# A change to a kernel

A Trainium2 kernel in raw Bass. Each change is traced through the code before it is run; then its result is given, and at the end why.

## The inputs

From the reference program:

~~~python
kernel_name = 'mk_adaln_d1_jaxref_r4_48d38d'
~~~

The reference program's inputs, by name, type and shape:

~~~text
L0_attn_x: float32 [4, 1024, 256]
L0_attn_w_qkv: float32 [768, 256]
L0_attn_b_qkv: float32 [768]
L0_attn_w_o: float32 [256, 256]
L0_attn_b_o: float32 [256]
L0_ffn_gate_weight: float32 [32, 256]
L0_ffn_e_score_correction_bias: float32 [32]
L0_ffn_experts_gate_up: float32 [32, 256, 256]
L0_ffn_experts_down: float32 [32, 256, 128]
L0_ffn_shared_gate_w: float32 [256, 256]
L0_ffn_shared_up_w: float32 [256, 256]
L0_ffn_shared_down_w: float32 [256, 256]
L0_c: float32 [4, 256]
L0_wmod: float32 [256, 1536]
~~~

## The kernel

This version passes the check below. Parts that the changes do not touch are left out, as marked.

~~~python
import itertools
from contextlib import ExitStack
import concourse.bass as bass
from concourse import mybir
from concourse.alu_op_type import AluOpType as ALU
ACT = mybir.ActivationFunctionType
F32 = mybir.dt.float32
BF16 = mybir.dt.bfloat16
I32 = mybir.dt.int32
AX = mybir.AxisListType
P = 128
B, S, D = 4, 1024, 256
H, HD = 16, 16
# ... lines 14 to 17 left out
CPB = S // CH
LN_EPS = 1e-5
HG = 4
NG = H // HG
KT = S // P
HALF = P // 2
TERMS = 3
QROWS = TERMS * HD
# ... lines 26 to 28 left out
E, TOPK = 32, 6
# ... lines 30 to 34 left out
WORD = 4
EBITS = 5
TILES = -(-((T * TOPK + E * (HALF - 1)) // HALF) // 2)
MIXED = E // 2
WHOLE = TILES - MIXED
CAP = T + P
LIST_ROWS = E * CAP + E * P
# ... lines 42 to 69 left out
SURE = 104
class Env:
    pass
def wait(eng, sem, value):
    if not isinstance(value, int) or value > 0:
        eng.wait_ge(sem, value)
class Chain:
    def __init__(self, eng, sem, base=0):
        self.eng, self.sem, self.count, self.links = eng, sem, base, 0
    def link(self, instruction):
# ... lines 80 to 82 left out
        self.eng.wait_ge(self.sem, self.count)
# ... lines 84 to 86 left out
    def ready(self):
        self.eng.wait_ge(self.sem, self.count)
# ... lines 89 to 105 left out
def load_group(sp, env, b, g, first=0, end=LOADS):
    n = 0
    for r in range(TERMS):
        for q_or_k, (rows, parts) in enumerate((((env.qa, env.qb), Q_PART), ((env.ka, env.kb), K_PART))):
            for x in range(2):
                for to, part in zip(rows, parts):
                    at = HALF * x + HD * r
                    of = ((g % 2) * HG + x * (HG // 2)) * HD
                    if first <= n < end:
                        sp.dma_start(
                            to[g][at:at + HD],
                            env.qk_parts[q_or_k, part[r], b, g // 2, of:of + HG // 2 * HD, :]
                            .rearrange("(h d) t -> d h t", d=HD)).then_inc(env.loaded[g], 16)
                    n += 1
    if first <= n < end:
# ... lines 121 to 123 left out
def projection_phase(nc, env):
# ... lines 125 to 130 left out
    with ExitStack() as ctx:
# ... lines 132 to 151 left out
        psT = ctx.enter_context(nc.psum_tensor("psT", [P, KC, CH], F32))
        psQK = ctx.enter_context(nc.psum_tensor("psQK", [P, QKT, CH], F32))
# ... lines 154 to 169 left out
        def _(sp):
# ... lines 171 to 173 left out
            def store(c):
                b, u = divmod(c, CPB)
# ... lines 176 to 199 left out
            at = QROWS
            sp.wait_ge(env.key_ones, 1)
            sp.dma_start(env.ka[0][HALF + at:HALF + at + 1], env.ka[0][at + 8:at + 9]).then_inc(ones_in, 16)
            for h in range(1, NG):
                sp.dma_start(env.ka[h][at:at + HALF + 1:HALF], env.ka[0][at + 8:at + 10]).then_inc(ones_in, 16)
# ... lines 205 to 344 left out
        def _(act):
# ... lines 346 to 357 left out
            def first(c, j):
# ... lines 359 to 364 left out
            def second(c, j):
# ... lines 366 to 371 left out
            def chunk(c):
                first(c, 0)
                second(c, 0)
                first(c, 1)
# ... lines 376 to 380 left out
                second(c, 1)
                if c + 2 < NCH:
                    deviation(c + 2)
                first(c, 2)
                first(c, 3)
                second(c, 2)
                second(c, 3)
# ... lines 388 to 397 left out
        def _(pe):
# ... lines 399 to 419 left out
            def modulation():
                pe.wait_ge(scalar_ok, 1)
                pe.wait_ge(wmod_c_in, 16)
                for n in range(2):
                    for m in range(KC):
                        for k in range(KC):
                            at = (n * KC + m) * B
                            last = nc.tensor.matmul(psQK[:, 0, at:at + B],
                                                    wmod_c[:, k, n * D + m * P:n * D + m * P + P], scT[:, k],
                                                    start=(k == 0), stop=(k == KC - 1))
                last.then_inc(product_ok, 1)
            def rows_modulation():
                pe.wait_ge(wmod_r_in, 16)
                pe.wait_ge(modulated, KC * NCH)
                for k in range(KC):
                    for n in range(4):
                        last = nc.tensor.matmul(psT[row_of[n], 0, 0:D], scT[:, k], wmod_r[:, k, n * D:(n + 1) * D],
                                                start=(k == 0), stop=(k == KC - 1))
                last.then_inc(product_ok, 1)
# ... lines 439 to 464 left out
class Ring:
    def __init__(self, pieces, total):
# ... lines 467 to 476 left out
        for step in range(STEPS * B * NG):
            c, w = divmod(step, WINDOW)
# ... lines 479 to 486 left out
def project_half(pe, env, c, half, to):
    if half == 0:
# ... lines 489 to 491 left out
    for i in range(TPC // 2):
        at = (half * TPC // 2 + i) * P
        for m in range(KC):
            mm = env.nc.tensor.matmul(out[:, i], env.vals[:, m, at:at + P], env.wo_g[:, m], start=(m == 0),
# ... lines 496 to 511 left out
def place(pe, env, c, to):
# ... lines 513 to 522 left out
def turned_out(act, env, c, k, of):
# ... lines 524 to 526 left out
    env.nc.scalar.activation(env.h2T_of(c)[:, k], of, ACT.Copy).then_inc(env.h2T_ok, 1)
def half_scores(act, env, c, of):
    act.wait_ge(env.gated, c + 1)
    wait(act, env.bent_turned, c)
    env.nc.scalar.activation(env.bent[:], of[:, 0:TPC * E], ACT.Tanh, scale=0.5).then_inc(env.bent_ok, 1)
def route_part(dve, env, chain, c, d, of):
# ... lines 533 to 541 left out
    def largest(of, width, top=env.top):
        for i in range(TPC):
            ins = v.max(top[:, i], of[:, i, 0:width])
        return ins
    def strike(of, keys, left):
        for i in range(TPC):
            ins = v.match_replace(left[:, i], keys[:, i], of[:, i], STRUCK)
        return ins
    if c < LAST and (d == VALUES or 56 <= d < 70 or d in (100, 104, 107, 109, 117, 118)):
        pass
# ... lines 552 to 558 left out
    elif d in (48, 52):
        half = (d - 48) // 4
        dve.wait_ge(env.projected, 2 * c + half + 1)
        dve.wait_ge(env.biased, c + 1)
        pair = slice(half * TPC // 2, (half + 1) * TPC // 2)
        v.tensor_tensor(env.x2[:, TPC * c + 2 * half:TPC * c + 2 * half + 2], of.rearrange("p (i d) -> p i d", i=2),
# ... lines 565 to 597 left out
    elif 61 <= d < 61 + 3 * ROUNDS:
        n, part = divmod(d - 61, 3)
# ... lines 600 to 647 left out
    elif c < LAST and d == 116:
        dve.wait_ge(env.placed, c + 1)
        wait(dve, env.placed_read, c)
        v.tensor_tensor(env.slot[:], of[:, 0:TPC * E].rearrange("p (i e) -> p i e", i=TPC),
                        bc(env.following[:, c % 2].unsqueeze(1), TPC, E), ALU.add).then_inc(env.picked, 1)
        v.tensor_tensor(env.following[:, (c + 1) % 2], of[:, TPC * E:(TPC + 1) * E], env.following[:, c % 2], ALU.add
# ... lines 654 to 710 left out
    elif d == 116:
        dve.wait_ge(env.placed, c + 1)
        wait(dve, env.placed_read, c)
        then(v.tensor_tensor(env.slot[:], of[:, 0:TPC * E].rearrange("p (i e) -> p i e", i=TPC),
                             bc(env.following[:, c % 2].unsqueeze(1), TPC, E), ALU.add))
        v.tensor_tensor(env.following[:, (c + 1) % 2], of[:, TPC * E:(TPC + 1) * E], env.following[:, c % 2], ALU.add
# ... lines 717 to 727 left out
def attention_phase(nc, env, block):
# ... lines 729 to 735 left out
    with ExitStack() as ctx:
# ... lines 737 to 766 left out
        def piece_at(n):
            n, x = divmod(n, 2)
            n, kh = divmod(n, 2)
            n, qt = divmod(n, KT // QH)
            qh, h = divmod(n, PAIRS)
            return x, h, qh, qt, kh
        def chunk_at(step):
            c, w = divmod(step, WINDOW)
# ... lines 775 to 784 left out
        def pieces_for(step):
            return divmod(4 * (step + AHEAD + KT), PIECES)
        @block.sync
        def _(sp):
# ... lines 789 to 791 left out
            def load_max(k):
                group, qh = divmod(k, QH)
# ... lines 794 to 801 left out
            def store(group):
                b, g = divmod(group, NG)
                sp.wait_ge(o_read, QH * (group + 1))
                for j in range(HG):
                    at = 2 * HD * j
                    sp.dma_start(env.den_d[b, g, j], o_sb[at + HD:at + HD + 1]).then_inc(den_stored, 16)
                for j in range(HG):
                    at = 2 * HD * j
                    sp.dma_start(env.o_d[b, g * HG + j].rearrange("m d r a -> d m (r a)"),
                                 o_sb[at:at + HD].rearrange("d (m r) a -> d m (r a)", m=KC)).then_inc(o_stored, 16)
# ... lines 812 to 814 left out
            def store_inverse(group):
                b, g = divmod(group, NG)
                sp.wait_ge(divided, group + 1)
                u, half = divmod(g, NG // CPB)
                sp.dma_start(env.inv_d[b, u, :, half * HG:(half + 1) * HG].rearrange("r j a -> j r a"), inverse[:]
# ... lines 820 to 823 left out
            def load_values(c, to, of):
                b, u = divmod(c, CPB)
                for m in range(KC):
                    sp.dma_start(
                        to[:, m].rearrange("p (h a) -> p h a", h=H // CPB),
                        of[b, u * H // CPB:(u + 1) * H // CPB].rearrange("h m d r a -> m (d r) h a")[m]
                        ).then_inc(env.vals_in, 16)
            def load_inverse(c):
                b, u = divmod(c, CPB)
# ... lines 833 to 848 left out
            def load_constants():
                for to, of in ((env.wo, env.woT), (env.gate_w, env.gateT), (env.wsg, env.wsgT), (env.wsd, env.wsdT)):
                    sp.dma_start(to[:], of.rearrange("(k p) n -> p k n", p=P)).then_inc(const_in, 16)
# ... lines 852 to 868 left out
            for group in range(NGR):
                c = group // 2 - 1
                if group:
                    finish_values(group - 1)
                    b, g = divmod(group - 1, NG)
# ... lines 874 to 893 left out
        def _(pool):
# ... lines 895 to 925 left out
            for k in range(WORD):
                g.memset(env.shift_w[:, k:k + 1], float(1 << (EBITS * k))).then_inc(env.consts, 1)
            g.memset(env.second[:], float(MIXED)).then_inc(env.consts, 1)
# ... lines 929 to 931 left out
            g.affine_select(out=env.second[:], in_=env.second[:], compare_op=ALU.is_gt, fill=0.0,
                            base=P + 2 - WORD - TILES, pattern=[[1, WORD]], channel_multiplier=1).then_inc(env.consts, 1)
            pool.wait_ge(env.consts, CONSTS - 1)
            g.tensor_tensor(env.tile_no[:, 1], env.tile_no[:, 1], env.second[:], ALU.subtract).then_inc(env.consts, 1)
# ... lines 936 to 1070 left out
        def _(dve):
# ... lines 1072 to 1119 left out
            for step in range(-AHEAD, ALL):
                group, first = pieces_for(step)
                for n in range(4):
                    beside(step, n)
                    if group < NGR:
                        piece_maximum(group, first + n)
                if group < NGR and (first + 4) % HALF_PIECES == 0:
                    finish(QH * group + first // HALF_PIECES)
            env.divide_last = lambda: divide(NGR - 1)
        @block.scalar
        def _(act):
# ... lines 1131 to 1147 left out
            for step in range(ALL):
# ... lines 1149 to 1155 left out
                group, s = divmod(step, STEPS)
# ... lines 1157 to 1162 left out
        def _(pe):
            def bank_free(user):
# ... lines 1165 to 1168 left out
                if before is None:
# ... lines 1170 to 1191 left out
            def scores(step, g, s, pair):
                wait(pe, exp_ok, 2 * (step - 1) + pair + 1)
                qh, kt = s // KT, s % KT
                for q, k, rows in ((qa, ka, QROWS + 1), (qb, kb, QROWS)):
                    for x in (0, 1) if pair == 0 else (1, 0):
                        part = slice(HALF * x, HALF * x + rows)
                        mm = nc.tensor.matmul(psE[:, pair, x], k[g][part, pair, kt * P:(kt + 1) * P],
                                              q[g][part, pair, qh * 512:(qh + 1) * 512], start=(q is qa),
                                              stop=(q is qb))
                mm.then_inc(scored, 1)
            def weighted_values(step):
                group, s = divmod(step, STEPS)
# ... lines 1204 to 1207 left out
                for h in range(HG):
                    x, pair = divmod(h, PAIRS)
# ... lines 1210 to 1212 left out
            def route_products(step):
# ... lines 1214 to 1224 left out
                elif w == PLACE:
                    place(pe, env, c, to)
# ... lines 1227 to 1230 left out
            for step in range(ALL):
                group, s = divmod(step, STEPS)
# ... lines 1233 to 1235 left out
                to, first = pieces_for(step)
                if to < NGR and first == 0:
                    pe.wait_ge(loaded[to % NG], 16 * LOADS * (to // NG + 1))
                scores(step, g, s, 0)
                if to < NGR:
                    piece(to, first)
                scores(step, g, s, 1)
                if to < NGR:
                    piece(to, first + 1)
                at_once = step >= WINDOW and step % WINDOW == GATE
                if at_once and to < NGR:
                    piece(to, first + 2)
# ... lines 1248 to 1251 left out
                elif to < NGR:
                    piece(to, first + 2)
                if to < NGR:
                    piece(to, first + 3)
# ... lines 1256 to 1258 left out
def load_gate_up(sp, env, first, end):
    sp.dma_start(env.gu_w[:, first:end], env.guT[first:end].rearrange("e (k p) n -> p e k n", p=P)).then_inc(env.gu_in, 16)
def numbers_in(eng, regs, of, top):
    eng.reg_load(regs, of)
    return [eng.snap(reg, min_val=0, max_val=top) for reg in regs]
def pad(eng, env, end):
    eng.dma_start(env.lists[bass.ds(end, HALF)], env.pad_row[0:HALF]).then_inc(env.pads_out, 16)
def scatter_chunk(nc, env, c, first=0, end=TPC * TOPK):
    for n in range(first, end):
        i, j = divmod(n, TOPK)
        nc.gpsimd.indirect_dma_start(
            env.lists[:, :], bass.IndirectOffsetOnAxis(ap=env.slot6_of(c)[:, i, j:j + 1], axis=0),
            env.rows_of(c)[:, i, :], None).then_inc(env.scattered[c % CPB], 16)
def closing_phase(nc, env, block):
# ... lines 1273 to 1278 left out
    with ExitStack() as ctx:
# ... lines 1280 to 1288 left out
        begun = env.chosen[:, 0:2]
# ... lines 1290 to 1304 left out
        env.kept = env.bent[:, 0:WORD + 1]
# ... lines 1306 to 1321 left out
        def _(sp):
# ... lines 1323 to 1325 left out
            for e in range(0, E, DOWN_PART):
                sp.dma_start(env.down_w[:, e:e + DOWN_PART], env.downT[e:e + DOWN_PART].rearrange("e p n -> p e n")
# ... lines 1328 to 1333 left out
        def _(act):
# ... lines 1335 to 1358 left out
            for half in range(2):
                act.dma_start(tiles[0:1, half * P:min((half + 1) * P, WHOLE)], table[0:min(P, WHOLE - half * P), half]
# ... lines 1361 to 1365 left out
        def _(dve):
# ... lines 1367 to 1388 left out
            def part(d, of=None):
                route_part(dve, env, steps, LAST, d, of)
# ... lines 1391 to 1403 left out
            def sure_tiles():
# ... lines 1405 to 1410 left out
                link(v.tensor_scalar(sure_cum[:], sure_cum[:], float(SURE), None, ALU.min))
# ... lines 1412 to 1415 left out
                v.tensor_scalar(tile_w[:], env.tile_no[:], float(SURE), -float(E), ALU.is_ge, ALU.mult)
# ... lines 1417 to 1458 left out
            link(v.tensor_tensor_scan(need_cum[:], env.ones_e[:], need_f[:], float(SURE), ALU.mult, ALU.add))
            v.tensor_tensor(total[:], need_cum[:], need_f[:], ALU.subtract)
            link(passed(past_rest, need_cum))
            link(v.tensor_tensor(begun, bc(total[:].unsqueeze(1), 2, E), bc(env.tile_no[:, :, WORD - 1:WORD], 2, E),
# ... lines 1463 to 1465 left out
            link(v.tensor_tensor(begun, past_rest[:, :, WORD - 1], begun, ALU.subtract))
            v.tensor_tensor(tile_e[:], tile_e[:], tile_w[:], ALU.add)
            link(v.tensor_tensor(rest_n[:, :, 1], begun, bc(sure[:].unsqueeze(1), 2, E), ALU.mult))
# ... lines 1469 to 1477 left out
            v.tensor_copy(env.kept[:, 0:WORD], tile_e[:, 1])
            link(v.tensor_copy(env.kept[:, WORD:WORD + 1], tile_r[:, 1:2]))
# ... lines 1480 to 1486 left out
        def _(pe):
            t_ = nc.tensor
            def shared_in(n, m, side):
# ... lines 1490 to 1494 left out
                done, kind = divmod(2 * (SC * n + m) + side - BANKS, 2)
# ... lines 1496 to 1525 left out
            for half in range(2):
                project_half(pe, env, LAST, half, psT[:, half])
# ... lines 1528 to 1541 left out
            place(pe, env, LAST, psGP[:])
# ... lines 1543 to 1548 left out
def expert_phase(nc, env, block):
    DEEP = 8
    HALVES = DEEP // 2
# ... lines 1552 to 1556 left out
    SPAIRS = SURE // 2
    ROUND = SURE // DEEP
    STEPS = TILES + 3
    UPPER = slice(WHOLE - P, P)
    ROWS = P - UPPER.start
    with ExitStack() as ctx:
        def sb(name, shape, dt=F32):
            return ctx.enter_context(nc.sbuf_tensor(name, shape, dt))
        gu_w = env.gu_w
        down_w = env.down_w
        place = env.wo_g[0:1].rearrange("o k d -> o (k d)").bitcast(I32).rearrange("o (t n) -> o t n", n=2)
        even = place.rearrange("o (p j) n -> o p (j n)", j=2)
# ... lines 1569 to 1574 left out
        weights = env.h2T[:]
# ... lines 1576 to 1581 left out
        (weights_ok, x_done, x_ok, dest_ok, gu_done, silu_ok, act_ok, a_done, a_ok, y_done, y_ok,
         marked) = (env.sem("ex_" + n) for n in (
            "weights_ok", "x_done", "x_ok", "dest_ok", "gu_done", "silu_ok", "act_ok", "a_done", "a_ok",
            "y_done", "y_ok", "marked"))
        rows_in, scattered = ([env.sem(f"ex_{n}{u}") for u in range(DEEP)] for n in ("rows_in", "scattered"))
        down_ok, mixed_ok = env.sem("ex_down_ok"), env.sem("ex_mixed_ok")
        downs = xT[:, :, D:2 * D]
        small = env.bent[UPPER]
        kept_e, kept_r = small[:, 0:WORD], small[:, WORD:WORD + 1]
        slot_no, half_e, half_w = (small[:, WORD * n:WORD * (n + 1)] for n in range(2, 5))
        half_r, whole_c, whole_r = (small[:, WORD * 5 + n:WORD * 5 + n + 1] for n in range(3))
        mixed_table = small[:, WORD * 6:WORD * 6 + 2].bitcast(I32)
        half_at, half_f, half_cum, half_now = (env.sfc[UPPER, n] for n in range(4))
        half_past = env.rank[UPPER]
        need_i, half_i = (env.unmasked[UPPER, n, 0:E].bitcast(I32) for n in range(2))
        env.landed = scattered
        env.x_ok, env.act_ok, env.a_ok, env.y_ok = x_ok, act_ok, a_ok, y_ok
        env.x_done, env.dest_ok = x_done, dest_ok
        def over_pairs(eng, pairs):
            for p in range(HALVES):
                pairs(p, p)
            with eng.Fori(1, ROUND) as i:
                for v in range(HALVES):
                    pairs(HALVES * i + v, v)
        def over_tiles(eng, body, passing):
            for u in range(DEEP):
                body(SURE + u, u)
                if u < 2:
                    passing(u)
            eng.wait_ge(env.table_out, 16 * 3)
            with eng.Fori(ROUND + 1, WHOLE // DEEP) as i:
                for u in range(DEEP):
                    body(DEEP * i + u, u)
            for s in range(WHOLE, STEPS):
                body(s, s % DEEP)
        def mixed(t):
            return isinstance(t, int) and t >= WHOLE
        def parts(t):
            return [slice(0, HALF), slice(HALF, P)] if mixed(t) else [slice(0, P)]
        def exists(t):
# ... lines 1622 to 1629 stand in the diff
            singly = 16 * ROUND * (u % 2)
            if mixed(t):
                eng.wait_ge(rows_in[u], 16 * (WHOLE // DEEP + 2 * ((t - WHOLE) // DEEP + 1)) - singly)
            elif isinstance(t, int):
                eng.wait_ge(rows_in[u], 16 * (t // DEEP + 1) - singly)
            else:
                eng.wait_ge(rows_in[u], (t - u) * (16 // DEEP) + 16 - singly)
        def wait_pair_rows(eng, p, v):
# ... lines 1638 to 1670 stand in the diff
            half_at = [sp.alloc_register(f"half_at{n}") for n in range(DEEP)]
            pad_at = [sp.alloc_register(f"pad_at{n}") for n in range(FIRST_PADS)]
            def pad_ends(first, n):
                return numbers_in(sp, pad_at[:n], env.pad_slot[0:1, bass.ds(first, n)], LIST_ROWS - HALF)
            def pair_of_tiles(t, u, row):
                wait(sp, x_done, t - DEEP + 2)
                wait(sp, dest_ok, t - DEEP + 2)
                sp.dma_start(pair_rows[u // 2], env.lists[bass.ds(row, 2 * P)].rearrange("(j p) n -> p j n", p=P)
                             ).then_inc(rows_in[u], 16)
            def pairs_of_round(i, pads=()):
                first = numbers_in(sp, at[:HALVES], even[0:1, bass.ds(HALVES * i, HALVES), 0], LIST_ROWS - 2 * P)
                for v in range(HALVES):
                    if isinstance(i, int) and i == 0 and 2 * v == TPC:
                        sp.wait_ge(env.closing_gu_done, 2 * 2 * (env.closing_chunks - 1))
                    pair_of_tiles(DEEP * i + 2 * v, 2 * v, first[v])
                    if v < len(pads):
                        pad(sp, env, pads[v])
            def tile(t, u, row):
                sp.wait_ge(x_done, t - DEEP + 1)
                sp.wait_ge(dest_ok, t - DEEP + 1)
                sp.dma_start(rows[u], env.lists[bass.ds(row, P)]).then_inc(rows_in[u], 16)
            def half_tiles(t, u, *both):
                sp.wait_ge(x_done, t - DEEP + 1)
                sp.wait_ge(dest_ok, t - DEEP + 1)
                for half, row in enumerate(both):
                    sp.dma_start(rows[u][half * HALF:(half + 1) * HALF], env.lists[bass.ds(row, HALF)]
                                 ).then_inc(rows_in[u], 16)
            sp.wait_ge(env.pads_known, 1)
            for end in pad_ends(0, FIRST_PADS):
                pad(sp, env, end)
            sp.wait_ge(env.table_out, 16 * 2)
            for u in range(CPB):
                sp.wait_ge(env.scattered[u], 16 * TPC * TOPK * ((LAST - u + CPB - 1) // CPB))
            pairs_of_round(0)
            for end in pad_ends(FIRST_PADS, ODD_PADS):
                pad(sp, env, end)
            with sp.Fori(1, 1 + PAD_ROUNDS) as i:
                pairs_of_round(i, pad_ends(PADS * i + (FIRST_PADS + ODD_PADS - PADS), PADS))
            with sp.Fori(1 + PAD_ROUNDS, ROUND) as i:
                pairs_of_round(i)
            sp.wait_ge(mixed_ok, 1)
            sp.dma_start(place[0:1, WHOLE:2 * P], mixed_table).then_inc(env.table_out, 16)
            sp.wait_ge(marked, 1)
            with sp.Fori(ROUND, WHOLE // DEEP) as i:
                first = numbers_in(sp, at, place[0:1, bass.ds(DEEP * i, DEEP), 0], LIST_ROWS - P)
                for u in range(DEEP):
                    tile(DEEP * i + u, u, first[u])
            sp.wait_ge(env.table_out, 16 * 3)
            for t in range(WHOLE, TILES, DEEP):
                first = numbers_in(sp, at, place[0:1, t:t + DEEP, 0], LIST_ROWS - HALF)
                second = numbers_in(sp, half_at, place[0:1, t + MIXED:t + MIXED + DEEP, 0], LIST_ROWS - HALF)
                for u in range(DEEP):
# ... lines 1723 to 1729 stand in the diff
                for j in range(2):
                    for k in range(KC):
                        mm = nc.tensor.transpose(psX[:, v % 2, (2 * k + j) * P:(2 * k + j + 1) * P],
                                                 rows[2 * v + j][:, k * P:(k + 1) * P], env.ident[:])
                mm.then_inc(x_done, 2)
            def gate_up_pair(p, n):
                if isinstance(p, int) and p == 1:
                    pe.wait_ge(env.y_read, env.closing_chunks)
                pe.wait_ge(x_ok, 2 * p + 2)
                pe.wait_ge(weights_ok, p + 1)
                wait(pe, act_ok, 2 * p - 2)
                for side in range(2):
                    for k in range(KC):
                        mm = nc.tensor.matmul(
                            psGU[:, n, side * 2 * P:(side + 1) * 2 * P],
                            weights[:, n, (2 * k + side) * INTER:(2 * k + side + 1) * INTER],
                            xT[:, n, k * 2 * P:(k + 1) * 2 * P], start=(k == 0), stop=(k == KC - 1))
                mm.then_inc(gu_done, 2)
            def down_pair(p, n, e):
                pe.wait_ge(act_ok, 2 * p + 2)
                for j in range(2):
                    wait(pe, y_ok, 2 * p + j - 1)
                    nc.tensor.matmul(psY[:, j, 0:D], act_e[:, n, j * P:(j + 1) * P],
                                     down_w[:, bass.ds(e, 1)].rearrange("p o n -> p (o n)"),
# ... lines 1754 to 1785 stand in the diff
                    for k in range(KC):
                        mm = nc.tensor.transpose(psX[:, u % 2, k * P:(k + 1) * P], rows[u][:, k * P:(k + 1) * P],
                                                 env.ident[:])
# ... lines 1789 to 1795 stand in the diff
                        pe.wait_ge(weights_ok, SPAIRS + t - WHOLE)
                    for k in range(KC):
                        for part in parts(t - 1):
                            w = (weights[:, n, k * 2 * INTER:(k + 1) * 2 * INTER] if part.start else
                                 gu_w[:, bass.ds(e, 1), k].rearrange("p o n -> p (o n)"))
                            mm = nc.tensor.matmul(psGU[part, n, 0:2 * INTER],
# ... lines 1802 to 1816 stand in the diff
                        pe.wait_ge(down_ok, t - 2 - WHOLE)
                    for part in parts(t - 3):
                        w = downs[:, n] if part.start else down_w[:, bass.ds(e, 1)].rearrange("p o n -> p (o n)")
                        mm = nc.tensor.matmul(psY[part, n, 0:D], actT[:, n, part], w, start=True, stop=True)
                    mm.then_inc(y_done, 1)
            pe.wait_ge(env.table_out, 16 * 2)
            pe.wait_ge(env.gu_in, 16 * NG)
            pe.wait_ge(env.down_in, 16 * (E // DOWN_PART))
            over_pairs(pe, pairs)
            over_tiles(pe, body, passing)
        @block.scalar
        def _(act):
            def copy_pair(p, v):
                act.wait_ge(x_done, 2 * p + 2)
                wait(act, gu_done, 2 * p - 2)
                nc.scalar.activation(xT[:, v % 2], psX[:, v % 2], ACT.Copy).then_inc(x_ok, 2)
            def fetch_weights(p, n, e):
                wait(act, gu_done, 2 * p - 2)
                nc.scalar.activation(weights[:, n], gu_w[:, bass.ds(e, 1)].rearrange("p o k n -> p (o k n)"), ACT.Copy
                                     ).then_inc(weights_ok, 1)
            def silu_pair(p, n):
# ... lines 1838 to 1853 stand in the diff
                if exists(t):
                    act.wait_ge(x_done, t + 1)
# ... lines 1856 to 1863 stand in the diff
                    act.wait_ge(gu_done, t)
                    wait(act, act_ok, t - 2)
                    nc.scalar.activation(silu[:, n, 0:INTER], psGU[:, n, 0:INTER], ACT.Silu).then_inc(silu_ok, 1)
# ... lines 1867 to 1875 stand in the diff
            act.wait_ge(env.table_out, 16 * 2)
            act.wait_ge(env.gu_in, 16 * NG)
            over_pairs(act, pairs)
            over_tiles(act, body, passing)
        @block.vector
        def _(dve):
            def dest(t, u, *which):
                wait_round(dve, scattered[u], t, u)
                both = rows[u][:, D:ROW].rearrange("p (k e) -> p k e", k=2)
                for part, e in zip(parts(t), which):
                    copy = nc.vector.tensor_copy(pair[part, u].unsqueeze(2), both[part, :, bass.ds(e, 1)].bitcast(I32))
                copy.then_inc(dest_ok, 1)
            def weigh(t, side, n):
                dve.wait_ge(y_done, t + 1)
                dve.wait_ge(dest_ok, t + 1)
                nc.vector.tensor_scalar(y[:, n], psY[:, side, 0:D], pair[:, n, 0:1].bitcast(F32), None,
                                        ALU.mult).then_inc(y_ok, 1)
            def multiply_pair(p, n):
                dve.wait_ge(silu_ok, 2 * p + 2)
                wait(dve, y_done, 2 * p - 2)
                nc.vector.tensor_tensor(act_e[:, n], psGU[:, n, 2 * P:4 * P], silu[:, n], ALU.mult).then_inc(act_ok, 2)
            def weigh_pair(p, v):
                for j in range(2):
                    weigh(2 * p + j, j, 2 * v + j)
            link = env.closing_chain.link
            v_ = nc.vector
            def odd_halves():
                link(v_.tensor_tensor(half_now, env.following[UPPER, 0], env.list_at[UPPER], ALU.subtract))
                link(v_.tensor_scalar(need_i, half_now, float(HALF - 1), None, ALU.add))
                link(v_.tensor_scalar(half_i, need_i, HALF.bit_length() - 1, 1, ALU.arith_shift_right, ALU.bitwise_and))
                link(v_.tensor_scalar(need_i, need_i, P.bit_length() - 1, None, ALU.arith_shift_right))
                v_.tensor_copy(half_f, half_i)
                link(v_.tensor_scalar(half_at, need_i, float(P), -1.0, ALU.mult, ALU.add))
                link(v_.tensor_tensor_scan(half_cum, env.ones_e[UPPER], half_f, 0.0, ALU.mult, ALU.add))
            def half_of_slot():
                link(v_.tensor_scalar(slot_no, env.tile_no[UPPER, 1], 2.0, -2.0 * WHOLE - E, ALU.mult, ALU.add))
                v_.tensor_tensor(half_now, half_cum, half_f, ALU.subtract)
                v_.tensor_tensor(half_at, half_at, env.list_at[UPPER], ALU.add)
                link(v_.scalar_tensor_tensor(out=slot_no, in0=env.second[UPPER], scalar=1.0 / MIXED, in1=slot_no,
                                             op0=ALU.mult, op1=ALU.add))
                link(v_.tensor_tensor(slot_no, slot_no, half_cum[:, E - 1:E].to_broadcast([ROWS, WORD]), ALU.add))
                v_.tensor_tensor(half_past, half_cum.unsqueeze(1).to_broadcast([ROWS, WORD, E]),
                                 slot_no.unsqueeze(2).to_broadcast([ROWS, WORD, E]), ALU.is_le)
            def row_of_half():
                link(v_.tensor_tensor(half_now, half_now, slot_no[:, WORD - 1:WORD].to_broadcast([ROWS, E]), ALU.is_le))
                link(v_.tensor_tensor(half_now, half_now, half_past[:, WORD - 1], ALU.subtract))
                link(v_.tensor_tensor(half_now, half_now, half_at, ALU.mult))
                v_.tensor_reduce(half_e, half_past, AX.X, ALU.add)
                v_.tensor_reduce(half_r, half_now, AX.X, ALU.add)
                v_.tensor_scalar(half_w, kept_e, float(E - 1), None, ALU.min)
                link(v_.tensor_scalar(whole_c, kept_e[:, WORD - 1:WORD], float(CAP), None, ALU.mult))
                link(v_.scalar_tensor_tensor(out=whole_r, in0=kept_r, scalar=float(P), in1=whole_c, op0=ALU.mult,
                                             op1=ALU.add))
            def mixed_tiles():
                v_.scalar_tensor_tensor(out=half_w, in0=slot_no, scalar=0.0, in1=half_w, op0=ALU.is_lt, op1=ALU.mult)
                link(v_.scalar_tensor_tensor(out=whole_r, in0=env.second[UPPER, WORD - 1:WORD], scalar=float(HALF // MIXED),
                                             in1=whole_r, op0=ALU.mult, op1=ALU.add))
                link(v_.scalar_tensor_tensor(out=whole_r, in0=slot_no[:, WORD - 1:WORD], scalar=0.0, in1=whole_r,
                                             op0=ALU.is_lt, op1=ALU.mult))
                v_.tensor_tensor(mixed_table[:, 0:1], whole_r, half_r, ALU.add)
                link(v_.tensor_tensor(half_w, half_w, half_e, ALU.add))
                link(v_.tensor_tensor(half_w, half_w, env.shift_w[UPPER], ALU.mult))
# ... lines 1938 to 1957 stand in the diff
                weigh_pair(SPAIRS - 2 + u, HALVES - 2 + u)
            def body(t, u):
                if exists(t - 2):
                    dve.wait_ge(a_done, t - 1 - SURE)
                    wait(dve, y_done, t - 4)
                    nc.vector.tensor_copy(actT[:, u % 2], psA[:, u % 2, 0:P]).then_inc(a_ok, 1)
                if exists(t - 1):
                    n = (u + 1) % 2
                    dve.wait_ge(silu_ok, t)
                    if isinstance(t, int) and t <= SURE + 2:
                        dve.wait_ge(y_done, 2 * (t - SURE + SPAIRS - 2))
                    wait(dve, a_done, t - 2 - SURE)
# ... lines 1970 to 1976 stand in the diff
                    weigh(t - 3, (u + 1) % 2, (u - 3) % DEEP)
            dve.wait_ge(env.table_out, 16 * 2)
            over_pairs(dve, pairs)
            over_tiles(dve, body, passing)
        @block.gpsimd
        def _(pool):
            def send(done, n):
                pool.wait_ge(y_ok, done)
                pool.sem_inc(env.consts, 1)
                nc.gpsimd.indirect_dma_start(
                    env.results[:, :], bass.IndirectOffsetOnAxis(ap=pair[:, n, 1:2], axis=0), y[:, n], None
                    ).then_inc(scattered[n], 16)
            def send_round(i, first):
                for k in range(DEEP):
                    send(DEEP * i + (k + first + 1 - DEEP), (first + k) % DEEP)
            lists = TPC * TOPK - env.early_lists
            first = TILES % DEEP
            unrolled = first + -(-(BETWEEN * lists - first) // DEEP) * DEEP
            for t in range(unrolled):
                send(t + 1, t % DEEP)
                if t % BETWEEN == 0 and t < BETWEEN * lists:
                    scatter_chunk(nc, env, LAST, env.early_lists + t // BETWEEN, env.early_lists + t // BETWEEN + 1)
            rounds = unrolled // DEEP
            mark_at = SURE // DEEP - 2
            with pool.Fori(1 + rounds, 1 + mark_at) as i:
                send_round(i, first)
            for u in range(CPB):
                pool.wait_ge(env.scattered[u], 16 * B * TPC * TOPK)
            pool.wait_ge(env.pads_out, 16 * E)
            nc.gpsimd.memset(mark[:], 0.0).then_inc(marked, 1)
            with pool.Fori(1 + mark_at, TILES // DEEP + 1) as i:
                send_round(i, first)
def combine_phase(nc, env, block):
    WIDE = 2
    NCH = T // P // WIDE
    BUFS = 4
    SUMS = 2
    SC = SHARED // P
    BANKS = 3
    late = [c * CH // P // WIDE + i for c in LATE for i in range(TPC // WIDE)]
    order = [*(c for c in range(NCH) if c not in late), *late]
    with ExitStack() as ctx:
# ... lines 2019 to 2023 left out
        half = TOPK // 2
        def rows_of_pe(n):
            return half - 1 if n < 6 or n >= NCH - 2 else half
# ... lines 2027 to 2074 left out
        def _(dve):
# ... lines 2076 to 2106 left out
            for n, c in enumerate(order):
# ... lines 2108 to 2112 left out
                for j in (*range(rows_of_pe(n), half), *range(half + 1, TOPK)):
                    chain.link(v.tensor_tensor(six[:, u, :, half], six[:, u, :, half], six[:, u, :, j], ALU.add))
                dve.wait_ge(halves_done, n + 1)
                v.tensor_tensor(six[:, u, :, half], six[:, u, :, half], psS[:, n % SUMS], ALU.add).then_inc(halves_read, 1)
                dve.wait_ge(halves_read, n + 1)
                chain.link(v.tensor_tensor(six[:, u, :, half], six[:, u, :, half],
                                           env.modb[:, b, 3].unsqueeze(1).to_broadcast([P, WIDE, D]), ALU.mult))
                wait(dve, stored[u], 16 * (n // BUFS))
                v.tensor_tensor(result[:, u], six[:, u, :, half], env.x2[:, WIDE * c:WIDE * (c + 1)], ALU.add
                                ).then_inc(added, 1)
        @block.tensor
        def _(pe):
            def late_in(k, m, side):
                if m == 0 and side == 0:
                    pe.wait_ge(*turned_in(k))
                done, kind = divmod(2 * (SC * k + m) + side - BANKS, 2)
# ... lines 2129 to 2157 left out
            pe.wait_ge(env.a_ok, TILES - SURE)
# ... lines 2159 to 2211 left out
def declare_routing(nc, env, ctx):
# ... lines 2213 to 2220 left out
    env.gu_w = env.wide[:, 0:E * KC * 2 * INTER].rearrange("p (e k n) -> p e k n", e=E, k=KC)
    env.down_w = env.wide[:, E * KC * 2 * INTER:].rearrange("p (e n) -> p e n", e=E)
# ... lines 2223 to 2252 left out
    env.before, env.ones = (sb(n, [P, P], BF16) for n in ("before", "ones"))
    numbers = sb("numbers", [P, 4, WORD])
    env.tile_no, env.second, env.shift_w = numbers[:, 0:2], numbers[:, 2], numbers[:, 3]
# ... lines 2256 to 2324 left out
~~~

## The check

Each version is built for the chip and then run in the instruction-level simulator with its race detector on. The run must end, and the outputs must be finite and agree with the reference within bounds. A version can fail by a data race, a semaphore race, a deadlock, NaN or inf, wrong values, a read of memory that it has not written, or a refusal by the build. The simulator fills memory that was never written with NaN and refuses most reads of bytes that still belong to an earlier tile.

## Change 1, to the kernel above

~~~diff
--- before.py
+++ after.py
@@ -1622,8 +1622,13 @@
             return not isinstance(t, int) or SURE <= t < TILES
         def known(p):
             return not isinstance(p, int) or p >= 0
-        def word_at(eng, at):
-            return eng.value_load(place[0:1, bass.ds(at, 1), 1], min_val=0, max_val=(1 << EBITS * WORD) - 1)
+        def load_words(eng, regs, first):
+            eng.reg_load(regs, place[0:1, bass.ds(first + (WORD - 1), len(regs), WORD), 1])
+        def words_in(eng, regs):
+            return [eng.snap(reg, min_val=0, max_val=(1 << EBITS * WORD) - 1) for reg in regs]
+        def words_at(eng, regs, first):
+            load_words(eng, regs, first)
+            return words_in(eng, regs)
         def in_word(word, n):
             return (word >> (EBITS * n)) & (E - 1)
         def wait_rows(eng, t, u):
@@ -1638,33 +1643,6 @@
             eng.wait_ge(rows_in[2 * v], 16 * (p // HALVES + 1) if isinstance(p, int) else (p - v) * (16 // HALVES) + 16)
         def wait_round(eng, sem, t, u):
             wait(eng, sem, 16 * (t // DEEP) if isinstance(t, int) else (t - u) * (16 // DEEP))
-        def halves(eng):
-            words = {}
-            def expert_of_half(t, half):
-                k, n = divmod(t - WHOLE, WORD)
-                if (half, k) not in words:
-                    words[half, k] = word_at(eng, WHOLE + half * MIXED + WORD * k + WORD - 1)
-                return in_word(words[half, k], n)
-            return expert_of_half
-        def experts(eng, over=None):
-            words = {}
-            def expert(t, u, back):
-                k, n = divmod(u - back + WORD - 1, WORD)
-                if isinstance(t, int):
-                    key = (t - u) // DEEP, k
-                else:
-                    key = "round", k
-                if key in words:
-                    pass
-                elif over is not None and k == DEEP // WORD and key[0] in ("round", ROUND):
-                    eng.reg_load(over, place[0:1, bass.ds(t - u + WORD * k, 1), 1])
-                    words[key] = eng.snap(over, min_val=0, max_val=(1 << EBITS * WORD) - 1)
-                elif over is not None and k == 0 and key[0] in ("round", ROUND):
-                    words[key] = eng.snap(over, min_val=0, max_val=(1 << EBITS * WORD) - 1)
-                else:
-                    words[key] = word_at(eng, t - u + WORD * k)
-                return in_word(words[key], n)
-            return expert
         @block.sync
         def _(sp):
             at = [sp.alloc_register(f"row_at{n}") for n in range(DEEP)]
@@ -1723,7 +1701,8 @@
                     half_tiles(t + u, u, first[u], second[u])
         @block.tensor
         def _(pe):
-            over = pe.alloc_register("word_over")
+            down_words = [pe.alloc_register(f"down_words{n}") for n in range(DEEP // WORD)]
+            tile_words = [pe.alloc_register(f"tile_words{n}") for n in range(DEEP // WORD + 1)]
             def turn_pair(p, v):
                 wait_pair_rows(pe, p, v)
                 wait(pe, x_ok, 2 * p - 2)
@@ -1754,32 +1733,28 @@
                                      start=True, stop=True).then_inc(y_done, 1)
             begun = [None, None]
             def pairs(p, v):
-                first = 2 * (p - v)
-                if v == 0:
-                    if isinstance(p, int):
-                        begun[0] = word_at(pe, 0)
-                    else:
-                        begun[0] = pe.snap(over, min_val=0, max_val=(1 << EBITS * WORD) - 1)
                 turn_pair(p, v)
                 if known(p - 1):
                     gate_up_pair(p - 1, (v + 1) % 2)
-                if v == 1:
-                    begun[1] = word_at(pe, first + WORD)
-                if v == 3:
-                    pe.reg_load(over, place[0:1, bass.ds(first + DEEP, 1), 1])
+                if v == 0:
+                    if isinstance(p, int):
+                        begun[1:] = words_at(pe, down_words[1:], 0)
+                    else:
+                        begun[:] = words_at(pe, down_words, 2 * p - WORD)
                 if known(p - 2):
-                    down_pair(p - 2, v % 2, in_word(*((begun[0], 0), (begun[0], 1), (begun[0], 3), (begun[1], 1))[v]))
-            expert, expert_of_half = experts(pe, over), halves(pe)
+                    down_pair(p - 2, v % 2, in_word(begun[v // 2], 2 * (v % 2)))
+            window = [None] * len(tile_words)
+            def expert_back(u, back):
+                return in_word(window[(u - back) // WORD + 1], (u - back) % WORD)
             def passing(u):
-                last = expert(SURE, 0, 2)
                 if u == 0:
                     gate_up_pair(SPAIRS - 1, 1)
-                    down_pair(SPAIRS - 2, 0, expert(SURE, 0, 3))
-                else:
-                    down_pair(SPAIRS - 1, 1, last)
+                    load_words(pe, tile_words, SURE - WORD)
+                    window[:] = words_in(pe, tile_words)
+                down_pair(SPAIRS - 2 + u, u, expert_back(2 * u, WORD))
             def body(t, u):
-                if u == 0 and exists(t - 1) and not mixed(t - 1):
-                    expert(t, u, 1)
+                if u == 0 and exists(t - 1):
+                    window[:] = words_in(pe, tile_words)
                 if exists(t):
                     wait_rows(pe, t, u)
                     wait(pe, x_ok, t - 1)
@@ -1789,7 +1764,7 @@
                     mm.then_inc(x_done, 1)
                 if exists(t - 1):
                     n = (u + 1) % 2
-                    e = expert_of_half(t - 1, 0) if mixed(t - 1) else expert(t, u, 1)
+                    e = expert_back(u, 1)
                     pe.wait_ge(x_ok, t)
                     wait(pe, act_ok, SURE - 2 if isinstance(t, int) and t == SURE + 1 else t - 2)
                     if mixed(t - 1):
@@ -1802,15 +1777,16 @@
                                                   xT[:, n, k * P + part.start:k * P + part.stop], w,
                                                   start=(k == 0), stop=(k == KC - 1))
                     mm.then_inc(gu_done, 1)
-                    if u + 1 < DEEP and exists(t) and not mixed(t):
-                        expert(t + 1, u + 1, 1)
+                if u == DEEP - 1:
+                    kept = expert_back(u, 3) if exists(t - 3) else None
+                    load_words(pe, tile_words, t + 1 - WORD)
                 if exists(t - 2):
                     pe.wait_ge(act_ok, t - 1)
                     wait(pe, a_ok, t - 3 - SURE)
                     nc.tensor.transpose(psA[:, u % 2, 0:P], act_e[:, u % 2, 0:P], env.ident[:]).then_inc(a_done, 1)
                 if exists(t - 3):
                     n = (u + 1) % 2
-                    e = expert_of_half(t - 3, 0) if mixed(t - 3) else expert(t, u, 3)
+                    e = kept if u == DEEP - 1 else expert_back(u, 3)
                     pe.wait_ge(a_ok, t - 2 - SURE)
                     wait(pe, y_ok, t - 4)
                     if mixed(t - 3):
@@ -1838,16 +1814,20 @@
                 act.wait_ge(gu_done, 2 * p + 2)
                 wait(act, act_ok, 2 * p - 2)
                 nc.scalar.activation(silu[:, n], psGU[:, n, 0:2 * P], ACT.Silu).then_inc(silu_ok, 2)
-            begun = [None]
+            pair_words = [act.alloc_register(f"pair_words{n}") for n in range(DEEP // WORD)]
+            half_words = [act.alloc_register(f"half_words{n}") for n in range(MIXED // WORD)]
+            begun, seconds = [None, None], []
+            def expert_of_second_half(t):
+                return in_word(seconds[(t - WHOLE) // WORD], (t - WHOLE) % WORD)
             def pairs(p, v):
-                if v % 2 == 0:
-                    begun[0] = word_at(act, 2 * p + WORD - 1)
+                if v == 0:
+                    begun[:] = words_at(act, pair_words, 2 * p)
                 if isinstance(p, int) and p == 0:
                     act.wait_ge(env.closing_y_done, env.closing_chunks - 1)
                     fetch_weights(p, v, in_word(begun[0], 0))
                 copy_pair(p, v)
                 if not isinstance(p, int) or p > 0:
-                    fetch_weights(p, v % 2, in_word(begun[0], 2 * (v % 2)))
+                    fetch_weights(p, v % 2, in_word(begun[v // 2], 2 * (v % 2)))
                 if known(p - 1):
                     silu_pair(p - 1, (v + 1) % 2)
             def body(t, u):
@@ -1856,8 +1836,10 @@
                     wait(act, gu_done, t - 1)
                     nc.scalar.activation(xT[:, u % 2, 0:D], psX[:, u % 2, 0:D], ACT.Copy).then_inc(x_ok, 1)
                 if exists(t) and mixed(t):
+                    if t == WHOLE:
+                        seconds.extend(words_at(act, half_words, WHOLE + MIXED))
                     nc.scalar.activation(
-                        weights[:, u % 2], gu_w[:, bass.ds(expert_of_half(t, 1), 1)].rearrange("p o k n -> p (o k n)"),
+                        weights[:, u % 2], gu_w[:, bass.ds(expert_of_second_half(t), 1)].rearrange("p o k n -> p (o k n)"),
                         ACT.Copy).then_inc(weights_ok, 1)
                 if exists(t - 1):
                     n = (u + 1) % 2
@@ -1867,9 +1849,8 @@
                 if exists(t - 2) and mixed(t - 2):
                     act.wait_ge(y_done, t - 3)
                     nc.scalar.activation(
-                        downs[:, u % 2], down_w[:, bass.ds(expert_of_half(t - 2, 1), 1)].rearrange("p o n -> p (o n)"),
+                        downs[:, u % 2], down_w[:, bass.ds(expert_of_second_half(t - 2), 1)].rearrange("p o n -> p (o n)"),
                         ACT.Copy).then_inc(down_ok, 1)
-            expert_of_half = halves(act)
             def passing(u):
                 if u == 0:
                     silu_pair(SPAIRS - 1, 1)
@@ -1938,20 +1919,21 @@
                 with nc.allow_low_precision(reason="whole numbers below 2 ** 20"):
                     v_.tensor_reduce(mixed_table[:, 1:2], half_w, AX.X, ALU.add).then_inc(mixed_ok, 1)
             table_parts = (odd_halves, half_of_slot, row_of_half, mixed_tiles)
-            begun = [None]
+            first_words, second_words = ([dve.alloc_register(f"{k}_words{n}") for n in range(DEEP // WORD)]
+                                         for k in ("first", "second"))
+            begun, seconds = [None, None], [None, None]
             def pairs(p, v):
-                if v % 2 == 0:
-                    begun[0] = word_at(dve, 2 * p + WORD - 1)
+                if v == 0:
+                    begun[:] = words_at(dve, first_words, 2 * p)
                 dve.wait_ge(x_done, 2 * p + 2)
                 for j in range(2):
-                    dest(2 * p + j, 2 * v + j, in_word(begun[0], 2 * (v % 2)))
+                    dest(2 * p + j, 2 * v + j, in_word(begun[v // 2], 2 * (v % 2)))
                 if known(p - 1):
                     multiply_pair(p - 1, (v + 1) % 2)
                 if known(p - 2):
                     weigh_pair(p - 2, (v - 2) % HALVES)
                 if isinstance(p, int):
                     table_parts[p]()
-            expert, expert_of_half = experts(dve), halves(dve)
             def passing(u):
                 if u == 0:
                     multiply_pair(SPAIRS - 1, 1)
@@ -1970,7 +1952,11 @@
                     nc.vector.tensor_tensor(act_e[:, n, 0:P], psGU[:, n, INTER:2 * INTER], silu[:, n, 0:INTER],
                                             ALU.mult).then_inc(act_ok, 1)
                 if exists(t):
-                    which = [expert_of_half(t, half) for half in range(2)] if mixed(t) else [expert(t, u, 0)]
+                    if u == 0:
+                        begun[:] = words_at(dve, first_words, t)
+                        if mixed(t):
+                            seconds[:] = words_at(dve, second_words, t + MIXED)
+                    which = [in_word(of[u // WORD], u % WORD) for of in ((begun, seconds) if mixed(t) else (begun,))]
                     dve.wait_ge(x_done, t + 1)
                     dest(t, u, *which)
                 if exists(t - 3):
~~~

### Trace

1. The diff, in order.
- `word_at` becomes `load_words`, `words_in` and `words_at`. They load several registers from `place[0:1, bass.ds(first + 3, len(regs), 4), 1]`.
- `halves` and `experts` are removed.
- PE: `over` is replaced by `down_words` (2 registers) and `tile_words` (3). `pairs`, `passing` and `body` index `begun` and `window`. At `u == DEEP - 1` the value `kept` is taken and `tile_words` reloaded.
- ACT: `pair_words` (2), `half_words` (4) and `seconds`.
- DVE: `first_words` and `second_words` (2 each), with `begun` and `seconds` lists.
- No semaphore, PSUM bank or tile shape changes; only register loads from `place` move.

2. Constants. T = 4096, so (24576 + 32*63)//64 = 415 and TILES = 208. MIXED = 16, WHOLE = 192, SURE = 104, SPAIRS = 52, ROUND = 13, STEPS = 211. `place` holds 256 entries of two int32. In the old code `divmod(u - back + 3, 4)` with `word_at(t - u + 4*k)` means that the word at position a holds tiles a-3..a, field n being tile a-3+n. The new load starts at first+3 and steps 4, so register j holds tiles first+4j..first+4j+3. Layouts agree.

3. Operand form. Does a multi-register strided load fit the engine? `numbers_in` already passes 8 registers over `place[0:1, bass.ds(DEEP * i, DEEP), 0]`, whose element step is 2; here at most 4 registers with step 8. The highest position is 223 (ACT), and even start + size*step = 211 + 16 = 227 lies below 256. In bounds under either reading of the slice end.

4. PE `pairs`.
- p=0: `begun[1:] = words_at(pe, down_words[1:], 0)` reads position 3, tiles 0..3.
- p=2, v=2: `down_pair(0, 0, in_word(begun[1], 0))`, tile 0. p=3: field 2, tile 2. At p=0 and 1 `known(p - 2)` is false, so `None` is never used.
- Loop i=1, v=0: first = 8-4 = 4, positions 7 and 11. v=0 takes pair 2, tile 4: field 0 of word 0. v=1: field 2, tile 6. v=2: word 1 field 0, tile 8. v=3: tile 10. All right.
- i=12: first = 92, positions 95 and 99; v=3 takes pair 49, tile 98, field 2 of the word 96..99. Right.

5. PE `passing`. `body(104, 0)` comes first; its `exists(103)` is false, so no window is needed. Then `load_words(pe, tile_words, 100)` reads 103, 107, 111. `expert_back(0, 4)`: -4//4+1 = 0, field 0, tile 100, pair 50. For u=1: `expert_back(2, 4)` is word 0, field 2, tile 102, pair 51. Between them `body(105, 1)` uses `expert_back(1, 1)`: word 1, field 0, tile 104. Right.

6. PE `body`, reload. At t=111, u=7: gate/up uses `expert_back(7, 1)`, word 2 field 2, tile 110, before the reload. Then `kept` = word 2 field 0, tile 108 = t-3. The reload at 108 reads 111, 115, 119. `body` with u=0 then snaps them in the loop: base 112, `back` 1 gives word 0 field 3 = 111; `back` 3 gives word 0 field 1 = 109. In the loop t = 8i+u, so the same holds; i=23 reloads at 188: 191, 195, 199. Since the window is set again at u=0 inside the loop body, no value from before the loop is used in it.

7. Is `kept` spoiled by the reload? Its register is rewritten before `w = ... bass.ds(e, 1)` is issued. `words_in` takes `eng.snap(reg, ...)`, which makes a value of the register's content at that point; a value straight from the register is the form that goes stale. The same expression, word 2 field 0, also served tile 108's gate/up at u=5. The printed lines do not show whether `snap` copies, so a small doubt stays, but a value that has been snapped is meant to outlive the register.

8. PE tail. `body(192, 0)` snaps tiles 188..191, 192..195, 196..199. Positions 195 and 199 are written by the `mixed_table` DMA and are the words the old `expert_of_half(t, 0)` read. `body(199, 7)` loads 199, 203, 207. `body(207, 7)` loads 207, 211, 215, all below 256 and written; the latter two are second halves that no index uses. `body(208, 0)`: `exists(207)` holds, the snap runs, word 0 field 3 = 207. t=209: -2 gives tile 206; t=210: -1 gives 207. Right.

9. Order of table reads against the two table writes. Positions 0..191 come from ACT's DMAs, and PE, ACT and DVE wait `env.table_out, 16 * 2` before `over_pairs`. Positions 192..255 come from SP's third DMA; `over_tiles` waits `16 * 3` after the first eight bodies. Before that wait the highest reads are 119 on PE, 111 on DVE and 103 on ACT, disjoint from 192..255. The first read at 192 or above follows the wait: PE at t=191, DVE and ACT at t=192. The Trainium skill says that only the full increment of 16 means a DMA's data has landed; these waits count full multiples. Is an unread byte loaded early? None is.

10. ACT. `pairs` v=0 loads positions 2p+3 and 2p+7; v selects `begun[v // 2]`, field 2*(v%2): for p=4..7 tiles 8, 10, 12, 14. The p=0 special call uses `begun[0]` after its load. At t=192 `seconds.extend` reads 211, 215, 219, 223; t=207 uses word 3 field 3. The down copy at t=209 uses tile 207 from the same list, in unrolled code. The old second-half positions were `WHOLE + MIXED + 4k + 3`, the same.

11. DVE. The generator gives exactly two lists to unpack. `pairs` as ACT: dest tiles 2p and 2p+1 share the pair's expert, as before. `body` u=0 loads t+3, t+7: t=104 gives 107, 111; the loop's last trip 187, 191; t=192 gives 195, 199 and 211, 215; t=200 gives 203, 207 and 219, 223. `which` has one entry for a whole tile and two for a mixed one, matching `parts(t)`. At t=208 `exists` is false and nothing loads.

12. Removed blocks. `experts` and `halves` carried no wait or increment, so no ordering goes with them. Printed lines name no remaining `word_at`, `expert(` or `over` register. Values stay within 20 bits, as the bound requires. Added registers are 5, 6 and 4 per engine; SP already allocates `at` and `half_at` of 8 each plus `pad_at`. The total available is not stated.

13. Forecast. Every index reaches the expert it reached before, and reads follow the writes that fill them. The riskiest new access is `kept` across the reload of `tile_words`; the snap in `words_in` closes it. A pass is expected, the residue being wrong values from a stale register or a refusal over registers.

Verdict before the run: it passes the check (chance of passing: 84 in 100).

### Result

The version passed the check. It also gave the right result on a Trainium2 chip.

## Why change 1 passed

A near version deadlocked:

~~~text
DeadlockException: Deadlock detected!
simulate(): machine quiescent with 5 timeline(s) still parked — deadlock:
  Core 0: DVE waits for ACT, ACT waits for PE, PE waits for DVE.
  The program has branches, so an instruction said to be still to come may never run.
  Core 0: DVE is stuck at I-17559 (EventSemaphore, just before kernel.py:1877): ex_silu_ok (Sem213) is 0 and must be >= 2. ACT I-16945 (Activation, kernel.py:1816) would add 2, but comes 46 instructions after I-16816, where ACT is stuck; 32 more instructions would add to it.
[cut]
~~~

From that version to this one:

~~~diff
--- before.py
+++ after.py
@@ -1818,4 +1818,6 @@
             half_words = [act.alloc_register(f"half_words{n}") for n in range(MIXED // WORD)]
             begun, seconds = [None, None], []
+            def expert_of_second_half(t):
+                return in_word(seconds[(t - WHOLE) // WORD], (t - WHOLE) % WORD)
             def pairs(p, v):
                 if v == 0:
@@ -1827,6 +1829,4 @@
                 if not isinstance(p, int) or p > 0:
                     fetch_weights(p, v % 2, in_word(begun[v // 2], 2 * (v % 2)))
-            def expert_of_second_half(t):
-                return in_word(seconds[(t - WHOLE) // WORD], (t - WHOLE) % WORD)
                 if known(p - 1):
                     silu_pair(p - 1, (v + 1) % 2)
~~~

The easiest place to break was not an index but where `expert_of_second_half` stands on ACT. In the passing version it precedes `def pairs(p, v):`, so `if known(p - 1):` and `silu_pair(p - 1, (v + 1) % 2)` remain the end of `pairs`.

In the near version the `def` cuts `pairs` short. Those two lines fall behind the helper's `return` and never run. ACT's first SiLU is then `silu_pair(SPAIRS - 1, 1)` in `passing`, after all the pairs.

The message fits: `ex_silu_ok` is 0 and DVE needs 2, which is `dve.wait_ge(silu_ok, 2 * p + 2)` in `multiply_pair` for p = 0. The increment that would come is ACT I-16945, 46 instructions beyond the one where ACT is stuck. The printed part of the message does not name the waits on PE and ACT. Likely PE is in `down_pair(0, ...)` at `pe.wait_ge(act_ok, 2 * p + 2)`, and ACT in `copy_pair(3, 3)` wanting `x_done` 8 when PE has given 6.

The rule comes from the code and the message: a wait needs its increment issued before its engine blocks on the waiter. The new word indexing also reaches the right tiles: for example, at t = 111 `kept` holds tile 108 before the reload.

The trace in hindsight. The forecast was right. Steps 4 to 11 decided it, by matching every new word index to its tile and the table reads to their waits.

Step 2 holds: the sum is 26592, `// HALF` floors it to 415, and the two minus signs around `// 2` round 207.5 up to 208. `T` itself is in left-out lines.

Step 10 checked ACT's indices without confirming that `silu_pair` still ends `pairs`, the point where the near version broke.

The passes in the simulator and on the chip settle step 7's doubt about `kept` and step 12's about the register total and a refusal, for this kernel.

To carry over. When a change inserts a helper function beside an engine's loop body, check by indentation that every wait and increment of that body still belongs to it and is not left behind the helper's return.
